# A change to a kernel

A Trainium2 kernel in raw Bass. Each change is traced through the code before it is run; then its result is given, and at the end why.

## The inputs

From the reference program:

~~~python
kernel_name = 'mk_adj_preln_d2_adj_r2_fd6dc4'
~~~

The reference program's inputs, by name, type and shape:

~~~text
x: float32 [8, 1024, 256]
adj: int32 [8, 1024, 1024]
L0_gnn_attn_w: float32 [3, 512]
L0_gnn_attn_b: float32 [3]
L0_gnn_W1: float32 [3, 256, 1024]
L0_gnn_b1: float32 [3, 1024]
L0_gnn_W2: float32 [3, 1024, 256]
L0_gnn_b2: float32 [3, 256]
L0_gnn_g1: float32 [3, 256]
L0_gnn_beta1: float32 [3, 256]
L0_gnn_g2: float32 [3, 256]
L0_gnn_beta2: float32 [3, 256]
L1_gnn_W: float32 [256, 256]
L1_gnn_a: float32 [512, 1]
~~~

## The kernel

This version passes the check below. Parts that the changes do not touch are left out, as marked.

~~~python
import math
from contextlib import ExitStack
import concourse.bass as bass
from concourse import mybir
P = 128
BATCH, N, D = 8, 1024, 256
LAYERS, FF = 3, 1024
NT = N // P
KD = D // P
FT = FF // P
HALF = N // 2
HT = NT // 2
# ... lines 13 to 16 left out
NF = 2 * FT
LAG = 2
GRING = 3
ORDER = [(0, 0), (1, 0), (0, 1), (1, 1), (0, 2), (2, 0), (0, 3), (1, 2), (2, 1), (3, 0), (1, 3), (2, 2),
         (3, 1), (4, 0), (2, 3), (3, 2), (4, 1), (5, 0), (3, 3), (4, 2), (5, 1), (6, 0), (4, 3), (5, 2),
         (7, 0), (6, 1), (7, 1), (6, 2), (7, 2), (5, 3), (6, 3), (7, 3)]
STEPS = len(ORDER)
STEP_OF = {gl: k for k, gl in enumerate(ORDER)}
RAW_AT = {0: 1, 3: 2, 7: 3, 11: 4, 15: 5, 19: 6, 23: 7}
GAT_AT = {5: 0, 8: 1, 12: 2, 16: 3, 20: 4, 24: 5, 28: 6, 29: 7}
LATE = {2, 3, 4, 26, 27, 28}
VERY_LATE = {1, 6, 24}
AHEAD = {11, 15, 19, 23}
END = 24
FREE_FB = {0, 7, 30, 31}
TAIL = {30, 31}
def is_gat(k):
    return ORDER[k][1] == LAYERS
# ... lines 35 to 38 left out
def variant(q):
    return "tail" if q in TAIL else "late" if q in LATE else "very late" if q in VERY_LATE else "ahead" if q in AHEAD else "early"
HALF_CARRY = {0, 7, 30, 31}
RB_CARRY = {0, 30, 31}
CARRY = {0} | {k for k in range(1, STEPS) if is_gat(k - 1) or k in VERY_LATE}
GAT_FFN_LATE = {5}
SUM_AT = {k if k in GAT_FFN_LATE else k + 1: g for k, g in GAT_AT.items() if g < 7}
MAX_FE = {2: (0,), 3: (1,), 4: (2,), 5: (3,), 6: (4,), 7: (5,), 8: (6,), 9: (7,)}
MAX_FC = {2: (0,), 3: (1,), 4: (2,), 5: (3,), 6: (4,), 7: (5, 6), 8: (7,)}
MAX_GX = {2: (0, 1), 3: (2, 3), 4: (4, 5), 5: (6, 7)}
# ... lines 49 to 55 stand in the diff
ALL16 = tuple(range(2 * NT))
TO12 = tuple(range(12))
# ... lines 58 to 61 left out
UNITS_FV = {19: (0, 1), 20: (2, 3), 21: (4, 5), 22: (6, 7), 23: (8, 9), END: (10, 11)}
UNITS_FG = {23: (0, 1), END: (2, 3, 4, 5, 6, 7)}
UNITS_FC = {11: (0, 1), 12: (2, 3), 13: (4, 5), 14: (6, 7), 15: (8, 9), 16: (10, 11), 17: (12, 13, 14, 15)}
# ... lines 65 to 73 stand in the diff
UNITS_G6 = {7: (0, 1), END: (2, 3, 4, 5, 6, 7)}
MAX_GL = {4: (0, 1), 5: (2, 3), 6: (4, 5), 7: (6, 7)}
UNITS_GL = {END: TO12}
# ... lines 77 to 88 stand in the diff
    q = k + 1
    if q >= STEPS:
        return dict(col=None, ct=None, s1=None, sj=None, row={}, units={}, shift={})
    v = variant(q)
    if q == 30:
        return dict(col=None, ct=0, s1=1, sj=1, row=MAX_TA, units=UNITS_TA, shift=SHIFT_TA)
    if q == 31:
        return dict(col=1, ct=2, s1=4, sj=3, row=MAX_TB, units=UNITS_TB, shift=SHIFT_TB)
    if q == 8:
        return dict(col=None, ct=1, s1=3, sj=5, r2=4, row=MAX_F8, units=UNITS_FE, shift=SHIFT_F8)
    if q == 7:
        return dict(col=None, ct=0, s1=1, sj=1, row=MAX_G6, units=UNITS_G6, shift=SHIFT_G6)
    if v == "ahead":
        return dict(col=None, ct=None, s1=None, sj=None, row={}, units=UNITS_GA, shift=SHIFT_GA)
    if v == "early":
        if is_gat(k - 1) and k - 1 in GAT_AT:
            return dict(col=None, ct=1, s1=2, sj=3, row=MAX_GL, units=UNITS_GL, shift=SHIFT_GL)
        if is_gat(k) and k in GAT_AT:
            return dict(col=None, ct=0, s1=1, sj=2, row=MAX_GX, units=UNITS_GE, shift=SHIFT_GE)
        if is_gat(k):
            return dict(col=None, ct=0, s1=2, sj=3, row=MAX_GE, units=UNITS_GE, shift=SHIFT_GE)
        if k in CARRY:
            return dict(col=None, ct=0, s1=1, sj=3, row=MAX_FD, units=UNITS_FE, shift=SHIFT_FE)
        if q + 1 in AHEAD:
            return dict(col=None, ct=0, s1=1, sj=2, row=MAX_FC, units=UNITS_FC, shift=SHIFT_FC)
        return dict(col=None, ct=0, s1=1, sj=2, row=MAX_FE, units=UNITS_FE, shift=SHIFT_FE)
# ... lines 115 to 127 stand in the diff
        return {0: (8, 9, 10, 11), 1: (12, 13), 2: (14, 15)}
    return {0: (12, 13), 1: (14, 15)}
def three_banks(q):
# ... lines 131 to 142 stand in the diff
    x_v = x.rearrange("b (t p) d -> b p t d", p=P)
    out_v = out.rearrange("b (t p) d -> b p t d", p=P)
    adj_v = adj.rearrange("b (t p) n -> b p t n", p=P)
    bb_scratch = nc.dram_tensor("bb_scratch", (LAYERS, D), f32).ap()
    w_scratch = nc.dram_tensor("w_scratch", (LAYERS, P, 4 * 2048), f16).ap()
    ctx = ExitStack()
    with ctx:
        def sb(name, shape, dt=f32):
            return ctx.enter_context(nc.sbuf_tensor(name, shape, dt))
        def ps(name, shape, dt=f32):
            return ctx.enter_context(nc.psum_tensor(name, shape, dt))
        def sem(name):
            return ctx.enter_context(nc.semaphore(name))
# ... lines 156 to 158 left out
        xx = sb("xx", [P, 3, NT, D + 2])
# ... lines 160 to 162 left out
        gT = sb("gT", [P, GRING, 2, HALF], f16)
# ... lines 164 to 169 left out
        aw = sb("aw", [P, LAYERS + 1, 2, D])
        ab = sb("ab", [P, LAYERS])
        nab = sb("nab", [P, LAYERS])
# ... lines 173 to 178 stand in the diff
        identb = sb("identb", [P, P], bf16)
        notib = sb("notib", [P, P], bf16)
        sel = sb("sel", [64, NT, P], bf16)
        sel8 = sb("sel8", [64, NT], bf16)
        cT = sb("cT", [64, P], bf16)
# ... lines 184 to 186 left out
        s1 = sb("s1", [P, NT])
# ... lines 188 to 210 left out
        v2, vn, va = (hTf[:, i * 4 * D:(i + 1) * 4 * D].bitcast(f32).rearrange("p (r d) -> p r d", r=2)
# ... lines 212 to 225 left out
        def row_bank(q):
            return FBB if q in FREE_FB else RB
# ... lines 228 to 235 left out
        FB = [FBB[:, i * HALF:(i + 1) * HALF] for i in range(2)]
        RB = ps("RB", [P, N])
        TH = ps("TH", [P, KD, 2 * P])
        TP = ps("TP", [P, KD, 2 * P])
# ... lines 240 to 245 stand in the diff
        aw0_ready = sem("aw0_ready")
# ... lines 247 to 271 left out
        ct_done = sem("ct_done")
# ... lines 273 to 289 left out
        wv_done = sem("wv_done")
        elu_exp = sem("elu_exp")
        elu_max = sem("elu_max")
# ... lines 293 to 309 left out
        cT_done = sem("cT_done")
        cc_done = sem("cc_done")
        x_done = sem("x_done")
# ... lines 313 to 316 left out
        ptl_done = sem("ptl_done")
# ... lines 318 to 323 stand in the diff
        mul_done = [sem(f"mul_done{i}") for i in range(2)]
# ... lines 325 to 329 left out
        LN1, LN2, LNR, LNG = range(4)
        def layer(k):
            return ORDER[k][1]
        def weight_loads(k):
            ls = [layer(i) for i in range(k + 1) if not is_gat(i)]
# ... lines 335 to 349 left out
        GAT_STEP = {g: STEP_OF[(g, 3)] for g in range(BATCH)}
        block = ctx.enter_context(nc.Block())
        @block.sync
        def _(sp):
# ... lines 354 to 365 left out
            def load_gb(gb, g, beta, l, s):
                sp.dma_start(gb[:, 0, :], g[l].partition_broadcast(P)).then_inc(s, 16)
                sp.dma_start(gb[:, 1, :], beta[l].partition_broadcast(P)).then_inc(s, 16)
# ... lines 369 to 424 left out
            def step(k):
# ... lines 426 to 432 left out
                if k in GAT_AT:
# ... lines 434 to 440 left out
                    else:
                        sp.wait_ge(nms_done, 8 * (GAT_STEP[5] + 1))
# ... lines 443 to 451 left out
                if k in RAW_AT:
                    r = RAW_AT[k]
                    if r >= 3:
                        sp.wait_ge(agg_done, 8 * GAT_STEP[r - 3] + 8)
# ... lines 456 to 490 left out
        def _(pool):
# ... lines 492 to 496 left out
            pool.memset(xx[:, :, :, D:D + 2], 1.0).then_inc(const_ready, 1)
# ... lines 498 to 513 left out
            def ln_rstd(kind, i, j):
                n = 4 * i + j + 1
                c = slice(2 * j, 2 * j + 2)
                pool.wait_ge(st_done[kind], 8 * i + 2 * j + 2)
                pool.tensor_scalar(ve[:, kind, c], mv[:, kind, c, 1], 1.0, EPS,
                                   op0=ALU.mult, op1=ALU.add).then_inc(eps_done[kind], 1)
                pool.tensor_scalar(ng[:, kind, c], mv[:, kind, c, 0], -1.0, 0.0,
                                   op0=ALU.mult, op1=ALU.add).then_inc(eps_done[kind], 1)
                pool.wait_ge(eps_done[kind], 2 * n)
                pool.tensor_tensor(out=rs[:, kind, c], in0=ve[:, kind, c], in1=mhalf[:, :], op=ALU.pow)\
                    .then_inc(pow_done[kind], 1)
                pool.wait_ge(pow_done[kind], n)
                pool.tensor_tensor(out=nb[:, kind, c], in0=ng[:, kind, c], in1=rs[:, kind, c],
                                   op=ALU.mult).then_inc(nb_done[kind], 1)
            def affine(kind, k, t):
                gb, s = ((gb1, gb1_ready), (gb2, gb2_ready))[kind]
                v = xc[:, k % 2, t, :]
                o = (v, xx[:, slot(k), t, 0:D])[kind]
# ... lines 532 to 537 stand in the diff
                    pool.wait_ge(norm_done[kind], n)
                pool.tensor_tensor(out=v, in0=v, in1=gb[:, 0, :], op=ALU.mult).then_inc(mul_done[kind], 1)
                pool.wait_ge(mul_done[kind], n)
                pool.tensor_tensor(out=o, in0=v, in1=gb[:, 1, :], op=ALU.add).then_inc(aff_done[kind], 1)
            def self_edges(g, t):
                pool.wait_ge(nm_done, 8 * g + t + 1)
                d = nm[:, g % 3, t, t * P:(t + 1) * P]
                pool.tensor_tensor(out=d, in0=d, in1=notib[:, :], op=ALU.mult).then_inc(dfix_done, 1)
            def x1_add(g, t):
                if t == 0:
                    pool.wait_ge(x1_ready, 16 * (g + 1))
                pool.wait_ge(aff_done[1], 8 * fi(STEP_OF[(g, 2)]) + t + 1)
# ... lines 550 to 557 stand in the diff
                ln_rstd(LN2, fi(k), 3)
                for t in range(HT, NT):
                    affine(LN2, k, t)
            def ffn_step(k):
                i = fi(k)
                raw, gat = RAW_AT.get(k), GAT_AT.get(k)
                def x1_pair(j):
                    if gat is not None:
# ... lines 566 to 569 left out
                low_first = not (k + 1 in VERY_LATE and raw is not None)
# ... lines 571 to 587 left out
                for n in range(NF):
# ... lines 589 to 596 left out
                    if n == 1:
# ... lines 598 to 601 left out
                        if k in GAT_FFN_LATE:
                            ln_rstd(LNG, gat, 2)
                            ln_rstd(LNG, gat, 3)
                    if raw is not None and early:
# ... lines 606 to 608 left out
                    if gat is not None and early and n in (1, 3, 5, 7):
                        ln_rstd(LNG, gat, n // 2)
                    if n == 12:
                        ln_rstd(LN2, i, 1)
# ... lines 613 to 619 stand in the diff
                if gat == 6:
                    node_sum(gat)
            def gat_step(k):
                g = ORDER[k][0]
                gat = GAT_AT.get(k)
                if gat is not None:
                    i = fi(k - 1)
                    ln_rstd(LN2, i, 2)
                    ln_rstd(LN2, i, 3)
                    for t in range(HT):
                        x1_add(gat, t)
                    affine(LN2, k - 1, 4)
                    affine(LN2, k - 1, 5)
                    final(g, 0)
                    affine(LN2, k - 1, 6)
# ... lines 635 to 654 left out
            def node_sum(g):
                acc = csum[:, g % 2, :]
                v = xx[:, g % 3, :, 0:D]
                for t in range(1, NT):
                    if t == 1 or t % 2 == 0:
                        pool.wait_ge(wv_done, 4 * g + t // 2 + 1)
                    if t > 1:
                        pool.wait_ge(part_done, 7 * g + t - 1)
                    pool.tensor_tensor(out=acc, in0=v[:, 0, :] if t == 1 else acc, in1=v[:, t, :],
                                       op=ALU.add).then_inc(part_done, 1)
            def biases():
# ... lines 666 to 668 left out
                pool.tensor_tensor(out=b2f, in0=b2f, in1=bef, op=ALU.add).then_inc(bb_done, 1)
            def gat_weight():
                gwf = hTf[:, 0:1024].bitcast(f32)
                gwh, gwl = (gw[:, i, :, :].rearrange("p k d -> p (k d)") for i in range(2))
                pool.tensor_scalar(gwf, gwf, W_SCALE, 0.0, op0=ALU.mult, op1=ALU.add).then_inc(gw_step, 1)
# ... lines 674 to 690 left out
        def _(act):
            def normalise(kind, k, t):
                i = fi(k) if kind in (LN1, LN2) else k
                act.wait_ge(nb_done[kind], 4 * i + t // 2 + 1)
# ... lines 695 to 702 left out
                act.activation(dst, src, ACT.Relu if kind in (LNR, LNG) else ACT.Identity,
                               bias=nb[:, kind, t:t + 1], scale=rs[:, kind, t:t + 1])\
                   .then_inc(norm_done[kind], 1)
# ... lines 706 to 708 left out
            def ht_high(k, j):
# ... lines 710 to 712 left out
                if j == 0 and k > 0 and is_gat(k - 1):
                    act.wait_ge(o_ready, 8 * (ORDER[k - 1][0] + 1))
                act.activation(hT[:, 0, :, 2 * P * j:2 * P * (j + 1)], TH[:, :, :], ACT.Copy)\
                   .then_inc(hth_done, 1)
            def gelu(k, n):
                i = NF * fi(k) + n
                f = n % FT
                act.wait_ge(f1_done, i + 1)
                if n == 0:
                    act.wait_ge(b1c_done, layer(k) + 1)
                src = FB[i % 2][:, :]
                act.activation(src, src, ACT.Gelu, bias=b1c[:, layer(k), f:f + 1], scale=1.0 / W_SCALE)\
                   .then_inc(gelu_done, 1)
                act.wait_ge(gelu_done, i + 1)
                if i >= GRING:
                    act.wait_ge(*second_done(i - GRING))
                act.activation(gT[:, i % GRING, 0, :], src, ACT.Copy).then_inc(ghi_done, 1)
            def exps(q, u):
                h, jt = divmod(u, NT)
                act.wait_ge(x_done, 16 * q + u + 1)
                v = pw[:, jt, h * HALF:(h + 1) * HALF]
                act.activation(v, v, ACT.Exp, bias=sj2[:, q % 2, jt:jt + 1]).then_inc(exp_done, 1)
            def r2_copy(q):
                act.wait_ge(row1_done, q + 1)
                if q > 0:
                    act.wait_ge(x_done, 16 * q)
                l = layer(q)
                if l < LAYERS:
                    act.activation(r2s[:, :], RB[:, :], ACT.Identity, bias=nab[:, l:l + 1],
                                   scale=-(1.0 - SLOPE)).then_inc(r2_done, 1)
                else:
                    act.activation(r2s[:, :], RB[:, :], ACT.Copy, scale=-(1.0 - SLOPE)).then_inc(r2_done, 1)
# ... lines 745 to 748 left out
            def gat_pair(g, j):
                act.wait_ge(pt_done, 4 * g + j + 1)
# ... lines 751 to 757 stand in the diff
                act.activation(vn[:, t % 2, :], vn[:, t % 2, :], ACT.Exp).then_inc(elu_exp, 1)
                act.activation(va[:, t % 2, :], v2[:, t % 2, :], ACT.Relu, scale=rden[:, t:t + 1])\
                   .then_inc(elu_max, 1)
            def piece_high(i):
# ... lines 762 to 765 left out
                if i % 2 == 0:
                    for kd in range(KD):
                        c = slice(kd * FF, (kd + 1) * FF)
                        ins = act.activation(hi[:, c], raw[:, c], ACT.Identity, bias=zero1[:, 0:1],
# ... lines 770 to 788 left out
            def closing(k):
                if k + 1 < STEPS:
# ... lines 791 to 803 left out
                    shifts(k, END)
                    done = [u for at, us in tabs["units"].items() if is_gat(k) and at < NT for u in us]
                    for u in range(len(done), NT):
                        exps(k + 1, u)
            def ffn_step(k):
# ... lines 809 to 812 left out
                for t in range(NT):
                    if k in HALF_CARRY:
                        for u in carried(k).get(t, ()):
                            exps(k, u)
                    if raw is not None and k + 1 in VERY_LATE and t % 2 == 1:
# ... lines 818 to 823 stand in the diff
                        r2_copy(k + 1)
                    shifts(k, t)
# ... lines 826 to 845 stand in the diff
                        piece_high(2 * k + n // 12)
                    if tabs["s1"] == 8 + n:
                        r2_copy(k + 1)
                    shifts(k, 8 + n)
                    if raw is not None and early and n in (5, 7, 8, 9):
                        normalise_pair(LNR, raw, (5, 7, 8, 9).index(n))
                    if k + 2 in AHEAD and n == 12:
                        r2_copy(k + 2)
                    if gat is not None and early:
# ... lines 855 to 858 left out
                        if n in (4, 6, 8, 10):
                            gat_pair(gat, n // 2 - 2)
# ... lines 861 to 942 left out
        def _(dve):
            col_count = [0]
            def statistics(kind, i, tiles, src):
                for t in tiles:
                    if 8 * i + t >= 2:
                        dve.wait_ge(st_done[kind], 8 * i + t - 1)
                    dve.bn_stats(st[:, kind, t % 2, :], src[:, t, 0:D]).then_inc(bs_done[kind], 1)
                for t in tiles:
                    dve.wait_ge(bs_done[kind], 8 * i + t + 1)
                    dve.bn_aggr(mv[:, kind, t, :], st[:, kind, t % 2, :]).then_inc(st_done[kind], 1)
# ... lines 953 to 965 left out
            def residual2(k, t):
# ... lines 967 to 971 left out
                ins = dve.scalar_tensor_tensor(out=v, in0=o, scalar=1.0 / W_SCALE, in1=v, op0=ALU.mult,
# ... lines 973 to 978 left out
            def scores(q, t):
                g, l = ORDER[q]
                src = xx[:, g % 3, t, 0:D]
                if l == 0:
                    dve.wait_ge(norm_done[LNR], 8 * g + t + 1)
                elif l == LAYERS:
                    dve.wait_ge(wv_done, 4 * g + t // 2 + 1)
                else:
                    dve.wait_ge(aff_done[1], 8 * fi(STEP_OF[(g, l - 1)]) + t + 1)
                n = scores_made[0]
                scores_made[0] += 1
                if n > 0:
                    dve.wait_ge(si_done, n)
                dve.tensor_tensor_reduce(out=junk[:, 0, :], in0=src, in1=aw[:, l, 0, :], scale=1.0,
                                         scalar=0.0, op0=ALU.mult, op1=ALU.add,
                                         accum_out=sc[:, q % 4, 1, t:t + 1]).then_inc(si_done, 1)
                if n > 0:
                    dve.wait_ge(sc_done, n)
                dve.tensor_tensor_reduce(out=junk[:, 1, :], in0=src, in1=aw[:, l, 1, :], scale=1.0,
                                         scalar=0.0, op0=ALU.mult, op1=ALU.add,
                                         accum_out=sc[:, q % 4, 0, t:t + 1]).then_inc(sc_done, 1)
            scores_made = [0]
            def col(ins):
# ... lines 1002 to 1016 left out
            def cT_copy(q):
                dve.wait_ge(ct_done, q + 1)
                dve.tensor_copy(cT[:, :], TPb[0:64, 0:P]).then_inc(cT_done, 1)
            def constants(q):
# ... lines 1021 to 1027 left out
                dve.wait_ge(col_step, col(ins))
# ... lines 1029 to 1054 left out
            def score(q, u):
# ... lines 1056 to 1059 left out
                dve.scalar_tensor_tensor(out=pw[:, jt, half], in0=r2s[:, half],
                                         scalar=sj8[:, q % 2, jt:jt + 1],
                                         in1=b,
                                         op0=ALU.max, op1=ALU.add).then_inc(x_done, 1)
# ... lines 1064 to 1068 left out
            def g_low(k, n):
                i = NF * fi(k) + n
                dve.wait_ge(ghi_done, i + 1)
                dve.tensor_tensor(out=gT[:, i % GRING, 1, :], in0=FB[i % 2][:, :], in1=gT[:, i % GRING, 0, :],
                                  op=ALU.subtract).then_inc(glo_odd if n % 2 else glo_even, 1)
# ... lines 1074 to 1089 left out
            def gat_edges(g):
# ... lines 1091 to 1094 left out
                for t in range(NT):
                    d = nm[:, g % 3, t, t * P:(t + 1) * P]
                    dve.scalar_tensor_tensor(out=d, in0=ident[:, :], scalar=dgm[:, t:t + 1], in1=d,
                                             op0=ALU.mult, op1=ALU.add).then_inc(dg_step, 1)
# ... lines 1099 to 1106 left out
            def elu_a(k, t):
# ... lines 1108 to 1116 left out
                dve.scalar_tensor_tensor(out=den[:, t:t + 1], in0=e, scalar=float(N), in1=o[:, D:D + 1],
                                         op0=ALU.mult, op1=ALU.add).then_inc(den_done, 1)
                dve.scalar_tensor_tensor(out=v2[:, t % 2, :], in0=csum[:, g % 2, :], scalar=e,
                                         in1=o[:, 0:D], op0=ALU.mult, op1=ALU.add)\
                   .then_inc(ob_free, 1)
                dve.wait_ge(den_done, n)
                dve.reciprocal(rden[:, t:t + 1], den[:, t:t + 1]).then_inc(rden_done, 1)
                dve.wait_ge(rden_done, 8 * k + t + 1)
# ... lines 1125 to 1137 stand in the diff
                               nm2[:, 6144:8192].bitcast(f16))
                if i % 2 == 0:
                    for kd in range(KD):
                        c = slice(kd * FF, (kd + 1) * FF)
                        ins = dve.scalar_tensor_tensor(out=lo[:, c], in0=raw[:, c], scalar=g1s[:, 1 + i // 2, kd:kd + 1],
                                                       in1=hi[:, c], op0=ALU.mult, op1=ALU.subtract)
                else:
                    ins = dve.scalar_tensor_tensor(out=lo, in0=raw, scalar=W_SCALE, in1=hi, op0=ALU.mult,
# ... lines 1146 to 1165 left out
            def prepare(k, at):
                tabs = prep_tables(k)
                tile_scores(k, at)
                if tabs["col"] == at:
                    columns(k + 1)
                if tabs["ct"] == at:
                    cT_copy(k + 1)
                    constants(k + 1)
                mask_rows(k + 1, tabs["row"].get(at, ()))
# ... lines 1175 to 1192 left out
            def ffn_step(k):
# ... lines 1194 to 1196 left out
                for t in range(NT):
                    if t in (4, 6):
                        ht_low(k, t // 2 - 2)
                    if t == 7:
                        prepare(k, 7)
                        g_low(k, 0)
                    residual1(k, t)
                    if t < 7:
                        prepare(k, t)
                    for u in carried(k).get(t, ()):
                        score(k, u)
                    if raw is not None and not early:
                        if t % 2 == 0:
                            raw_statistics(raw, t // 2)
                        edges(raw, t)
                    if k == 0 and t in (3, 5, 6):
# ... lines 1213 to 1221 stand in the diff
                        if n == 0:
                            gat_statistics(gat, 2)
                            gat_statistics(gat, 3)
                        if n in (1, 5):
                            ht_low(k, 2 + n // 5)
                        if n in (1, 2, 3, 5):
# ... lines 1228 to 1235 stand in the diff
                        ht_low(k, 2 + n // 4)
                    if k < 2 and n == 7:
# ... lines 1238 to 1240 left out
                    if n == 8:
# ... lines 1242 to 1247 stand in the diff
                            columns(k + 2)
# ... lines 1249 to 1252 left out
                    if n == 14 and k in SUM_AT and k not in GAT_FFN_LATE:
                        gat_sum(SUM_AT[k])
# ... lines 1255 to 1258 left out
                    if raw is not None:
                        if not early:
                            if n < 4:
                                scores(RAW_STEP[raw], 2 * n)
# ... lines 1263 to 1265 left out
                        else:
# ... lines 1267 to 1271 left out
                            if n >= 8:
                                scores(RAW_STEP[raw], n - 8)
                    if gat is not None and early:
# ... lines 1275 to 1280 left out
                        if n == 13 and gat == 6:
# ... lines 1282 to 1289 stand in the diff
                if k in GAT_FFN_LATE:
                    unit_scores(k, END)
                for t in range(HT, NT):
                    residual2(k, t)
                if k not in GAT_FFN_LATE:
                    unit_scores(k, END)
                statistics2(k, 2)
                statistics2(k, 3)
                if k in GAT_FFN_LATE:
# ... lines 1299 to 1301 left out
                if k + 2 in AHEAD:
                    mask_rows(k + 2, MAX_AHEAD[END])
                elif nxt is not None and k + 3 not in AHEAD:
                    if k in GAT_FFN_LATE:
                        scores(nxt, 0)
                        scores(nxt, 1)
                    scores(nxt, 2)
                    scores(nxt, 3)
            def gat_step(k):
                gat = GAT_AT.get(k)
                for t in range(NT):
# ... lines 1313 to 1323 stand in the diff
                    if k == 30 and t < 2:
                        scores(31, 4 + 2 * t)
                        scores(31, 5 + 2 * t)
                    prepare(k, t)
                    if not early_units:
                        for u in carried(k).get(t, ()):
                            score(k, u)
                    for u in prep_tables(k)["units"].get(t, ()):
                        score(k + 1, u)
                    if k == 29 and t == 3:
# ... lines 1334 to 1340 stand in the diff
                    for t in range(HT):
                        scores(GAT_STEP[gat], t)
                    return
                if k == 6:
                    finish(k)
                    tile_scores(k, END)
# ... lines 1347 to 1350 left out
            def w0_low(m):
# ... lines 1352 to 1354 left out
                if m < KD:
                    dve.scalar_tensor_tensor(out=wb[:, 1, c], in0=raw[:, c], scalar=g1s[:, 0, m:m + 1],
                                             in1=wb[:, 0, c], op0=ALU.mult, op1=ALU.subtract).then_inc(w0_lo, 1)
# ... lines 1358 to 1366 left out
            dve.memset(zero1[:, :], 0.0).then_inc(zero_done, 1)
# ... lines 1368 to 1373 left out
            for j in range(NT // 2):
                scores(0, 2 * j)
                scores(0, 2 * j + 1)
                if j == 1:
                    dve.wait_ge(wct_done, 1)
                    dve.tensor_copy(wc[:, :], THf[:, 0:LAYERS * (FT + 2 * KD)]).then_inc(wc_done, 1)
                    dve.wait_ge(wc_done, 1)
                    dve.tensor_scalar(g1s[:, :, :], g1c, W_SCALE, None, ALU.mult).then_inc(g1s_done, 1)
# ... lines 1382 to 1390 left out
            dve.wait_ge(aw_ready, 16 * LAYERS)
# ... lines 1392 to 1397 left out
        def _(pe):
            th_after, tp_after = [], []
# ... lines 1400 to 1430 left out
            def transpose_h(k, j):
                pe.wait_ge(norm_done[LN1], 8 * fi(k) + 2 * j + 2)
                if th_after:
                    pe.wait_ge(*th_after[-1])
# ... lines 1435 to 1485 left out
            def transpose_c(q):
# ... lines 1487 to 1491 left out
                tp_after.append((cT_done, q + 1))
            def spread(v, done, bank):
                for t in range(NT):
                    ins = mm(bank[:, t * P:(t + 1) * P], sel[32 * v:32 * v + 32, t, :],
                             cT[32 * v:32 * v + 32, :], True, True)
# ... lines 1497 to 1502 stand in the diff
            def spread_sj(q):
                if q in FREE_FB:
                    if q == 0:
                        pe.wait_ge(cT_done, 1)
                    else:
                        pe.wait_ge(max_done, 8 * q)
                        pe.wait_ge(glo_even, NF // 2 * fi(q))
                        pe.wait_ge(glo_odd, NF // 2 * fi(q))
                else:
                    pe.wait_ge(r2_done, q + 1)
                spread(0, rowj_done, row_bank(q))
            def unit(q, u):
                h, jt = divmod(u, NT)
                b = score_bank(q, u)
                if u == 0 and q in FREE_FB:
                    pe.wait_ge(r2_done, q + 1)
                elif u == 0:
# ... lines 1520 to 1522 left out
                if b == "TH" and th_after:
# ... lines 1524 to 1535 stand in the diff
                ins.then_inc(mt_done, 1)
                if b == "TH":
                    th_after.append((x_done, 16 * q + u + 1))
                elif b == "TP":
                    tp_after.append((x_done, 16 * q + u + 1))
            def gat_transpose(g, j):
# ... lines 1542 to 1546 left out
                                           ident[:, :])
                ins.then_inc(pt_done, 1)
# ... lines 1549 to 1557 stand in the diff
                        mm(o, v[:, 0, kd, rows], gw[:, 0, kd, :], kd == 0, False)
# ... lines 1559 to 1565 stand in the diff
                else:
                    pe.wait_ge(wv_done, 4 * g + 4)
# ... lines 1568 to 1570 left out
                else:
                    for jt in range(NT):
                        ins = mm(TPf[:, 0:D], onesf[:, :], xx[:, g % 3, jt, 0:D], jt == 0, jt == NT - 1)
                ins.then_inc(cs_done, 1)
                tp_after.append((csc_done, g + 1))
            def prepare(k, at):
                tabs = prep_tables(k)
                if tabs["ct"] == at:
                    transpose_c(k + 1)
                if tabs["s1"] == at:
                    spread_s1(k + 1)
                if tabs["sj"] == at:
                    spread_sj(k + 1)
                for u in tabs["units"].get(at, ()):
                    unit(k + 1, u)
            def ffn_step(k):
                gat = GAT_AT.get(k)
                early = gat is not None and k not in GAT_FFN_LATE
                for t in range(NT):
# ... lines 1590 to 1596 left out
                    prepare(k, t)
# ... lines 1598 to 1601 left out
                for n in range(NF):
                    prepare(k, 8 + n)
                    if k + 2 in AHEAD:
# ... lines 1605 to 1607 left out
                            spread_s1(k + 2)
# ... lines 1609 to 1616 stand in the diff
                        transpose_h(k, 3)
                    if k < 2 and n == 6:
                        bias_product(1 + k)
                    if early and n in (6, 8, 10, 12):
                        gat_product(gat, (n - 6) // 2)
                    if early and n in (3, 5, 7, 9):
                        gat_transpose(gat, (n - 3) // 2)
                    if k in SUM_AT and n == (14 if k in GAT_FFN_LATE else 13):
                        gat_colsum(SUM_AT[k])
                    if n + LAG < NF:
                        hidden(k, n + LAG)
                    second(k, n)
                prepare(k, END)
            def gat_step(k):
# ... lines 1631 to 1639 stand in the diff
                        if t >= 4:
                            gat_transpose(gat, t - 4)
# ... lines 1642 to 1645 left out
                if gat is not None:
                    gat_product(gat, 3)
                prepare(k, END)
# ... lines 1649 to 1651 left out
            n = LAYERS * (FT + 2 * KD)
            pe.wait_ge(rows_ready, 16 * 3)
            pe.transpose(THf[:, 0:n], st1[0:n, 1920:2048], ident[0:n, 0:n]).then_inc(wct_done, 1)
# ... lines 1655 to 1669 left out
def kernel(**inputs):
# ... lines 1671 to 1676 left out
    for name in _INS:
        a = _np.ascontiguousarray(inputs[name])
        arrays[f"in_{name}"] = a
        args.append(nc.dram_tensor(f"in_{name}", a.shape, _mybir.dt.from_np(a.dtype),
                                   kind="ExternalInput").ap())
# ... lines 1682 to 1685 left out
~~~

## The check

Each version is built for the chip and then run in the instruction-level simulator with its race detector on. The run must end, and the outputs must be finite and agree with the reference within bounds. A version can fail by a data race, a semaphore race, a deadlock, NaN or inf, wrong values, a read of memory that it has not written, or a refusal by the build. The simulator fills memory that was never written with NaN and refuses most reads of bytes that still belong to an earlier tile. The race detector takes semaphore waits and drains, with what follows from them, as order. Queue order serves between TensorE's matmuls and transposes, except in the row-tile case below; on another engine it does not order a compute instruction's write after an earlier compute instruction's read, whatever the distance. It also counts as data races, when nothing orders them, two engines on one PSUM bank and 32-partition quadrant, reads included; two matmuls from different row tiles of one tiling mode into one bank and quadrant; and two Pool instructions in which different Q7 cores both read or both write the same 16 partitions, the cores being counted from each operand's start partition. A wait on an engine's compute instruction covers its earlier compute instructions. Most reads of SBUF or PSUM bytes last written under another tensor's name are refused, padding included.

## Change 1, to the kernel above

~~~diff
--- before.py
+++ after.py
@@ -49,7 +49,7 @@
 MAX_FD = {3: (0, 1), 4: (2,), 5: (3, 4), 6: (5,), 7: (6, 7)}
 MAX_FL = {7: (0, 1), 8: (2, 3), 9: (4,), 10: (5, 6), 11: (7,)}
 MAX_FV = {15: (0, 1), 16: (2, 3), 17: (4, 5), 18: (6, 7)}
-MAX_FG = {19: (0, 1), 20: (2, 3), 21: (4, 5), 22: (6, 7)}
+MAX_FG = {20: (0, 1), 21: (2, 3), 22: (4, 5), 23: (6, 7)}
 MAX_GE = {3: (0,), 4: (1, 2), 5: (3, 4), 6: (5, 6), 7: (7,)}
 MAX_AHEAD = {21: (0,), 22: (1, 2), 23: (3, 4), END: (5, 6, 7)}
 ALL8 = tuple(range(NT))
@@ -65,9 +65,9 @@
 MAX_TA = {1: (0,), 2: (1, 2), 3: (3, 4), 4: (5,), 5: (6,), 6: (7,)}
 SHIFT_TA = {4: (0, 1), 5: (2, 3), END: (4, 5, 6, 7)}
 UNITS_TA = {6: (0, 1), 7: (2, 3), END: (4, 5, 6, 7)}
-MAX_TB = {3: (0,), 4: (1, 2), 5: (3, 4), 6: (5, 6), 7: (7,)}
-SHIFT_TB = {6: (0, 1), 7: (2, 3), END: (4, 5, 6, 7)}
-UNITS_TB = {7: (0, 1), END: (2, 3, 4, 5, 6, 7)}
+MAX_TB = {3: (0, 1, 2, 3), 4: (4, 5), 5: (6, 7)}
+SHIFT_TB = {4: (0, 1), 5: (2, 3), 6: (4, 5), 7: (6, 7)}
+UNITS_TB = {6: (0, 1), 7: (2, 3), END: (4, 5, 6, 7, 8, 9, 10, 11)}
 MAX_F8 = {5: (0, 1), 6: (2, 3), 7: (4, 5), 8: (6,), 9: (7,)}
 MAX_G6 = {2: (0,), 3: (1, 2, 3), 4: (4,), 5: (5, 6), 6: (7,)}
 SHIFT_G6 = {4: (0, 1), 5: (2, 3), END: (4, 5, 6, 7)}
@@ -77,12 +77,12 @@
 SHIFT_GL = {6: (0, 1), 7: (2, 3), END: (4, 5, 6, 7)}
 UNITS_GE = {END: TO12}
 UNITS_GA = {4: (0, 1), 5: (2, 3), 6: (4, 5), 7: (6, 7), END: (8, 9, 10, 11)}
-SHIFT_FE = {6: (0, 1), 7: (2, 3), 11: (4,), 12: (5,), 13: (6,), 14: (7,)}
+SHIFT_FE = {6: (0, 1), 7: (2,), 10: (3,), 11: (4,), 12: (5,), 13: (6,), 14: (7,)}
 SHIFT_F8 = {7: (0,), 8: (1,), 9: (2,), 10: (3,), 12: (4, 5), 13: (6, 7)}
 SHIFT_FL = {10: (0, 1), 11: (2, 3), 13: (4,), 14: (5,), 15: (6,), 16: (7,)}
 SHIFT_FV = {18: (0, 1), 19: (2, 3), 20: (4, 5), 21: (6, 7)}
-SHIFT_FG = {21: (0, 1), 22: (2, 3), END: (4, 5, 6, 7)}
-SHIFT_FC = {6: (0, 1), 7: (2, 3), 10: (4,), 11: (5,), 12: (6,), 13: (7,)}
+SHIFT_FG = {22: (0, 1), 23: (2, 3), END: (4, 5, 6, 7)}
+SHIFT_FC = {6: (0, 1), 7: (2,), 10: (3,), 11: (4,), 12: (5,), 13: (6,), 14: (7,)}
 SHIFT_GE = {6: (0, 1), 7: (2, 3), END: (4, 5, 6, 7)}
 SHIFT_GA = {0: (0, 1), 1: (2, 3), 2: (4, 5), 3: (6, 7)}
 def prep_tables(k):
@@ -115,13 +115,17 @@
     if v == "late":
         return dict(col=3, ct=4, s1=5, sj=6, row=MAX_FL, units=UNITS_FL, shift=SHIFT_FL)
     if k in GAT_FFN_LATE:
-        return dict(col=15, ct=16, s1=17, sj=18, row=MAX_FG, units=UNITS_FG, shift=SHIFT_FG)
+        return dict(col=16, ct=17, s1=18, sj=19, row=MAX_FG, units=UNITS_FG, shift=SHIFT_FG)
     if not is_gat(k):
         return dict(col=None, ct=12, s1=13, sj=14, row=MAX_FV, units=UNITS_FV, shift=SHIFT_FV)
     return dict(col=END, ct=END, s1=END, sj=END, row={END: ALL8}, units={END: TO12}, shift={END: ALL8})
 def carried(k):
     if k not in CARRY:
         return {}
+    if k == 30:
+        return {1: (8, 9, 10, 11), 2: (12, 13, 14, 15)}
+    if k == 31:
+        return {0: (12, 13, 14, 15)}
     if k in HALF_CARRY:
         return {1: (8, 9, 10, 11), 2: (12, 13), 3: (14, 15)}
     if k - 1 in GAT_FFN_LATE:
@@ -131,12 +135,16 @@
     return q > 0 and q not in CARRY and not is_gat(q - 1) and q - 1 not in GAT_AT
 def score_bank(q, u):
     if q in RB_CARRY:
+        if q == 30 and u > 11:
+            return ("TH", "R1", "R0", "TH")[u - 12]
         return ("TH", "TP")[u % 2] if u in (8, 9, 12, 13) else ("R0", "R1")[u % 2]
     if q in CARRY and u in (8, 9, 12, 13, 14, 15):
         return ("TH", "TP")[u % 2]
     if three_banks(q):
         return ("R0", "R1", "TH")[u % 3]
     return ("R0", "R1")[u % 2]
+def same_bank(q, u):
+    return max((v for v in range(u) if score_bank(q, v) == score_bank(q, u)), default=None)
 def build(nc, x, adj, attn_w, attn_b, W1, b1, W2, b2, g1, beta1, g2, beta2, gatW, gata, out):
     f32, f16, bf16, i32 = mybir.dt.float32, mybir.dt.float16, mybir.dt.bfloat16, mybir.dt.int32
     ALU, ACT = mybir.AluOpType, mybir.ActivationFunctionType
@@ -173,6 +181,7 @@
         wc = sb("wc", [P, LAYERS * (FT + 2 * KD)])
         g1s = sb("g1s", [P, LAYERS, KD])
         zero1 = sb("zero1", [P, 1])
+        warm1 = sb("warm1", [P, 1])
         onesf = sb("onesf", [P, P])
         gw = sb("gw", [P, 2, KD, D], f16)
         ident = sb("ident", [P, P])
@@ -240,6 +249,8 @@
         THf = TH[:, :, :].rearrange("p a b -> p (a b)")
         TPf = TP[:, :, :].rearrange("p a b -> p (a b)")
         TPb = TPf.bitcast(bf16)
+        def product_bank(g, j):
+            return RB[:, HALF * (j % 2):HALF * (j % 2 + 1)] if g == 0 else THf
         BANK = {"TH": THf, "TP": TPf, "R0": RB[:, 0:HALF], "R1": RB[:, HALF:N]}
         const_ready = sem("const_ready")
         aw_ready = sem("aw_ready")
@@ -318,6 +329,7 @@
         csc_done = sem("csc_done")
         elu_min = sem("elu_min")
         elu_sum = sem("elu_sum")
+        less_one = sem("less_one")
         eps_done = [sem(f"eps_done{i}") for i in range(4)]
         pow_done = [sem(f"pow_done{i}") for i in range(4)]
         nb_done = [sem(f"nb_done{i}") for i in range(4)]
@@ -532,6 +544,10 @@
                 n = 8 * fi(k) + t + 1
                 if t == 0:
                     pool.wait_ge(s, 32 * (fi(k) + 1))
+                    if kind == LN2 and layer(k) == LAYERS - 1:
+                        pool.tensor_scalar(gb[:, 1, :], gb[:, 1, :], 1.0, -1.0, op0=ALU.mult, op1=ALU.add)\
+                            .then_inc(less_one, 1)
+                        pool.wait_ge(less_one, ORDER[k][0] + 1)
                 if kind == LN1:
                     pool.wait_ge(ht_done, 4 * fi(k) + t // 2 + 1)
                 else:
@@ -550,8 +566,12 @@
                 v = x1_of(g)[:, t, :]
                 pool.tensor_tensor(out=v, in0=v, in1=xx[:, g % 3, t, 0:D], op=ALU.add).then_inc(x1_done, 1)
             def final(g, t):
-                pool.wait_ge(elu_sum, 8 * g + t + 1)
+                n = 8 * g + t + 1
                 v = x1_of(g)[:, t, :]
+                pool.wait_ge(elu_exp, n)
+                pool.tensor_tensor(out=v, in0=v, in1=vn[:, t % 2, :], op=ALU.add).then_inc(elu_sum, 1)
+                pool.wait_ge(elu_max, n)
+                pool.wait_ge(elu_sum, n)
                 pool.tensor_tensor(out=v, in0=v, in1=va[:, t % 2, :], op=ALU.add).then_inc(o_ready, 1)
             def tail(k):
                 ln_rstd(LN2, fi(k), 2)
@@ -613,7 +633,7 @@
                     if n == 13:
                         affine(LN2, k, 0)
                         affine(LN2, k, 1)
-                    if n == (9 if k in GAT_FFN_LATE else 5) and k in SUM_AT:
+                    if n == (9 if k in GAT_FFN_LATE else 7) and k in SUM_AT:
                         node_sum(SUM_AT[k])
                 affine(LN2, k, 2)
                 affine(LN2, k, 3)
@@ -751,7 +771,7 @@
                 act.activation(xgT_of(g, j)[:, 0, :, :], TP[:, :, :], ACT.Copy).then_inc(pth_done, 1)
             def gat_values(g, j):
                 act.wait_ge(wh_done, 4 * g + j + 1)
-                act.activation(xx[:, g % 3, 2 * j:2 * j + 2, 0:D], THf[:, :].rearrange("p (a d) -> p a d", a=2),
+                act.activation(xx[:, g % 3, 2 * j:2 * j + 2, 0:D], product_bank(g, j).rearrange("p (a d) -> p a d", a=2),
                                ACT.Copy, scale=1.0 / W_SCALE).then_inc(wv_done, 1)
             def elu(g, t):
                 act.wait_ge(elu_min, 8 * g + t + 1)
@@ -818,6 +838,8 @@
                         normalise_pair(LNR, raw, t // 2)
                     if t in (4, 6):
                         ht_high(k, t // 2 - 2)
+                    if t == 6:
+                        act.activation(warm1[:, :], zero1[:, :], ACT.Gelu)
                     if t in (2, 4, 6):
                         normalise_pair(LN1, k, t // 2 - 1)
                     if tabs.get("r2", tabs["s1"]) == t and (t > 1 or k in CARRY):
@@ -826,20 +848,21 @@
                     if t == 7 and k in GAT_FFN_LATE:
                         normalise_pair(LNG, gat, 0)
                 for n in range(NF):
-                    if n != 2 or k in GAT_FFN_LATE:
+                    if n != 2:
                         gelu(k, n)
                     if n == 1:
                         ht_high(k, 2)
-                        if k not in GAT_FFN_LATE:
-                            gelu(k, 2)
+                        if k in GAT_FFN_LATE:
+                            gat_pair(gat, 0)
+                        gelu(k, 2)
                         normalise_pair(LN1, k, 3)
                     if k in GAT_FFN_LATE:
-                        if n in (1, 2, 3, 5):
+                        if n in (2, 3, 5):
                             gat_pair(gat, (1, 2, 3, 5).index(n))
                         if n in (1, 2, 3):
                             normalise_pair(LNG, gat, n)
-                        if n in (2, 3, 5, 6):
-                            gat_values(gat, (2, 3, 5, 6).index(n))
+                        if n in (3, 4, 5, 7):
+                            gat_values(gat, (3, 4, 5, 7).index(n))
                     if n == (4 if k in GAT_FFN_LATE else 3):
                         ht_high(k, 3)
                     if k < 2 and n in (5, 12):
@@ -1125,13 +1148,6 @@
                 dve.wait_ge(ob_free, bank_uses(k) + t + 1)
                 dve.tensor_scalar(vn[:, t % 2, :], v2[:, t % 2, :], rden[:, t:t + 1], 0.0, ALU.mult,
                                   ALU.min).then_inc(elu_min, 1)
-            def elu_b(k, t):
-                n = 8 * ORDER[k][0] + t + 1
-                dve.wait_ge(elu_exp, n)
-                dve.wait_ge(elu_max, n)
-                dve.scalar_tensor_tensor(out=va[:, t % 2, :], in0=vn[:, t % 2, :], scalar=-1.0,
-                                         in1=va[:, t % 2, :], op0=ALU.add, op1=ALU.add)\
-                   .then_inc(elu_sum, 1)
             def piece_low(i):
                 dve.wait_ge(piece_hi, i + 1)
                 raw, hi, lo = (nm2[:, 0:4096].bitcast(f32), nm2[:, 4096:6144].bitcast(f16),
@@ -1213,9 +1229,8 @@
                         w0_low((3, 5, 6).index(t))
                     if k in GAT_FFN_LATE and t in (5, 6):
                         gat_statistics(gat, t - 5)
+                g_low(k, 1)
                 for n in range(NF):
-                    if n > 0:
-                        g_low(k, n)
                     if k == 0 and n == 1:
                         w0_low(3)
                     if k in GAT_FFN_LATE:
@@ -1228,8 +1243,8 @@
                             gat_low(gat, (1, 2, 3, 5).index(n))
                         if n == 6:
                             gat_edges(gat)
-                        if n in (3, 4, 6, 7):
-                            j = (3, 4, 6, 7).index(n)
+                        if n in (4, 5, 6, 8):
+                            j = (4, 5, 6, 8).index(n)
                             scores(GAT_STEP[gat], 2 * j)
                             scores(GAT_STEP[gat], 2 * j + 1)
                     if n in (1, 4) and k not in GAT_FFN_LATE:
@@ -1242,6 +1257,8 @@
                         for t in range(HT):
                             residual2(k, t)
                     unit_scores(k, 8 + n)
+                    if 1 <= n < NF - 1:
+                        g_low(k, n + 1)
                     prepare(k, 8 + n)
                     if k + 2 in AHEAD:
                         if n == 8:
@@ -1282,8 +1299,8 @@
                             gat_edges(7)
                         if n >= 8:
                             scores(GAT_STEP[gat], n - 8)
-                    if k + 2 in AHEAD and n in (1, 3, 5, 7):
-                        scores(k + 2, n // 2)
+                    if k + 2 in AHEAD and n in (4, 5, 6, 7):
+                        scores(k + 2, n - 4)
                     if nxt is not None and n >= 14 and k + 2 not in AHEAD and k + 3 not in AHEAD \
                             and k not in GAT_FFN_LATE:
                         scores(nxt, n - 14)
@@ -1313,11 +1330,9 @@
                     if gat is not None and t >= 5:
                         gat_low(gat, t - 5)
                     elu_a(k, t)
-                    if t >= 1:
-                        elu_b(k, t - 1)
                     if gat is not None and t in (1, 2, 4, 5):
                         gat_statistics(gat, (1, 2, 4, 5).index(t))
-                    early_units = (k == 6 and t == 2) or (k in HALF_CARRY and t != 2)
+                    early_units = (k == 6 and t == 2) or (k in HALF_CARRY and (t != 2 or k == 30))
                     if early_units:
                         for u in carried(k).get(t, ()):
                             score(k, u)
@@ -1334,7 +1349,6 @@
                         gat_sum(6)
                     if k == 30 and t == 6:
                         gat_sum(7)
-                elu_b(k, NT - 1)
                 if gat is not None:
                     gat_low(gat, 3)
                     finish(k)
@@ -1497,6 +1511,8 @@
                 ins.then_inc(done, 1)
             def spread_s1(q):
                 pe.wait_ge(cT_done, q + 1)
+                if q == GAT_STEP[0]:
+                    pe.wait_ge(wv_done, 4)
                 if q > 0:
                     pe.wait_ge(x_done, 16 * q - (4 if q - 1 in CARRY and q - 1 not in RB_CARRY else 0))
                 spread(1, row1_done, RB)
@@ -1524,12 +1540,8 @@
                     pe.wait_ge(*th_after[-1])
                 elif b == "TP":
                     pe.wait_ge(*tp_after[-1])
-                elif three_banks(q):
-                    if u >= 3:
-                        pe.wait_ge(x_done, 16 * q + u - 2)
-                elif u >= 2:
-                    ring = (10, 11, 14, 15) if q in RB_CARRY else (10, 11) if q in CARRY else ()
-                    pe.wait_ge(x_done, 16 * q + (u - 3 if u in ring else u - 1))
+                elif same_bank(q, u) is not None:
+                    pe.wait_ge(x_done, 16 * q + same_bank(q, u) + 1)
                 for i in range(HT):
                     ins = mm(BANK[b][:, i * P:(i + 1) * P], nms[:, HT * h + i, jt * P:(jt + 1) * P],
                              identb[:, :], True, True)
@@ -1549,9 +1561,14 @@
                 tp_after.append((ptl_done, 4 * g + j + 1))
             def gat_product(g, j):
                 pe.wait_ge(ptl_done, 4 * g + j + 1)
-                pe.wait_ge(*th_after[-1])
+                if g > 0:
+                    pe.wait_ge(*th_after[-1])
+                elif j < 2:
+                    pe.wait_ge(x_done, 16 * GAT_STEP[0])
+                else:
+                    pe.wait_ge(wv_done, j - 1)
                 for i in range(2):
-                    o = THf[:, i * D:(i + 1) * D]
+                    o = product_bank(g, j)[:, i * D:(i + 1) * D]
                     rows = slice(i * P, (i + 1) * P)
                     for kd in range(KD):
                         v = xgT_of(g, j)
@@ -1559,7 +1576,8 @@
                         mm(o, v[:, 0, kd, rows], gw[:, 1, kd, :], False, False)
                         ins = mm(o, v[:, 1, kd, rows], gw[:, 0, kd, :], False, kd == KD - 1)
                 ins.then_inc(wh_done, 1)
-                th_after.append((wv_done, 4 * g + j + 1))
+                if g > 0:
+                    th_after.append((wv_done, 4 * g + j + 1))
             def gat_colsum(g):
                 if g < 7:
                     pe.wait_ge(part_done, 7 * g + 7)
@@ -1609,8 +1627,8 @@
                         if n == 12:
                             spread_sj(k + 2)
                     if k in GAT_FFN_LATE:
-                        if n in (1, 2, 4, 5):
-                            gat_product(gat, (1, 2, 4, 5).index(n))
+                        if n in (2, 3, 4, 6):
+                            gat_product(gat, (2, 3, 4, 6).index(n))
                         if n in (0, 1, 2, 4):
                             gat_transpose(gat, (0, 1, 2, 4).index(n))
                     if n == (3 if k in GAT_FFN_LATE else 2):
@@ -1631,9 +1649,12 @@
                 gat = GAT_AT.get(k)
                 for t in range(NT):
                     aggregate(k, t)
-                    prepare(k, t)
+                    if k != 30 or t != 2:
+                        prepare(k, t)
                     for u in carried(k).get(t, ()):
                         unit(k, u)
+                    if k == 30 and t == 2:
+                        prepare(k, t)
                     if gat is not None:
                         if t >= 5:
                             gat_product(gat, t - 5)
~~~

### Trace

1. Hunks in order.
- MAX_FG, MAX_TB, SHIFT_TB, UNITS_TB, SHIFT_FE, SHIFT_FG, SHIFT_FC: stage keys. The late table becomes `col=16, ct=17, s1=18, sj=19`.
- `carried`: special cases for 30 and 31. `score_bank`: q=30, u 12 to 15. `same_bank`: new wait rule for banks.
- `warm1`: SBUF [P,1]. `product_bank`: RB halves for g=0. `less_one`: new semaphore.
- Pool `affine`: beta2 minus 1 at layer 2. Pool `final`: two adds; DVE `elu_b` goes.
- Pool: `node_sum` stage 7 instead of 5. ACT: Gelu warm-up; reordered pairs and values.
- DVE: `g_low` order, GAT score stages, AHEAD score stages, early units for k=30.
- PE: `wv_done` wait in `spread_s1`, product waits, product stages, order at k=30, t=2.

2. Value of the moved minus one. Old: va = (exp − 1) + relu, then v += va. New: beta2 − 1 enters xx at layer 2, `x1_add` carries it into v, and `final` adds exp and relu. The sum agrees. Does the shifted layer output reach anything else? `scores` for l == LAYERS waits on `wv_done`, so it reads GAT values. How LNG takes its statistics is left out; if it reads this sum, a constant shift over D cancels in mean and variance.

3. `less_one`. Layer-2 steps occur in graph order 0 to 7 (steps 4, 7, 11, 15, 19, 23, 27, 28), so `ORDER[k][0] + 1` counts 1 to 8. The beta write follows `pool.wait_ge(s, 32 * (fi(k) + 1))`, which implies a load per FFN step, so the subtraction does not compound. The add reads gb after the `less_one` wait. The operands are SBUF fp32, legal on Pool.

4. `final` and the removed `elu_b`. The removed block took waits on `elu_exp` and `elu_max`; both are now in `final`. First add: waits `elu_exp` n, reads vn, increments `elu_sum`. Second: waits `elu_max` n and `elu_sum` n, reads va, increments `o_ready`. Each count runs 8*g+t+1 as before.
Could DVE rewrite vn at t+2 under Pool's read? `elu_a`'s opening waits are left out. ACT `elu` has only `elu_min` ahead of its va write, so the passing code must already order Pool's va read of t−2 before the rewrite; its visible route is through `elu_min`, hence through DVE. That same Pool add now follows the vn add, so the order carries over.

5. `warm1`: ACT alone writes it, nobody reads it. zero1 is written by an early DVE memset; ACT waits on later DVE work (normalisation through Pool's `st_done` wait) before t=6, and such a wait covers earlier DVE instructions.

6. `g_low`: tile 0 at t=7, tile 1 before the loop, tiles 2 to 15 at n=1 to 14. Fifteen plus one, no repeat. Does tile 1 block? `gelu(k,1)` needs hidden 1, issued in advance under LAG=2. PE n=0 needs tile 0 only, PE n=1 needs tile 1. No cycle. In step n, DVE needs gelu n+1, whose hidden came at PE n−1 after `g_low` n−1.

7. k=5, gat 0, by hand. PE n=0: transpose 0. ACT n=1: pair 0, then gelu 2. DVE n=1: low 0. PE n=1: transpose 1. PE n=2: product 0, transpose 2. ACT n=2: pair 1; n=3: pair 2, values 0. DVE n=4: scores 0 and 1 on `wv_done` 1. PE n=3: product 1; n=4: product 2 waits `wv_done` 1; n=6: product 3 waits 2. ACT values 3 at n=7; DVE n=8 scores 6 and 7, then `columns(6)` at stage 16. Each waits only on an earlier stage or on work preceding it.
Could pair 2 overwrite xgT under product 0, if the buffer is a ring of two? Pair 2 waits `pt_done` 3, from a transpose queued after product 0 on PE, and a wait covers earlier instructions. Pair 3 likewise follows product 1.

8. RB for g=0. Steps 0 to 5 of scores give x_done 96 = 16*6, the value product 0 and 1 wait for. Bank halves alternate; products 2 and 3 wait for values 0 and 1. `spread_s1(6)` waits `wv_done` 4 before rewriting RB. PE on one half and ACT on the other are different banks, which the PSUM page of the Trainium skill allows.

9. `same_bank` against the old ring: q in CARRY, u=10 finds 6, count 7; old u−3 is 7. RB_CARRY u=14 finds 10. Three banks: u−3, count u−2. u=1 finds none, as before. All agree.

10. k=30. Carried 8 to 11 at t=1, 12 to 15 at t=2 in TH, R1, R0, TH. Unit 13 finds 11, unit 14 finds 10, unit 15 waits on x_done for 12. DVE scores these before `cT_copy(31)` at t=2 (early units), and PE issues them before `transpose_c`. The two orders match, so no hang. `spread_s1(31)` waits x_done 496, all sixteen.

11. q=31: units 0 to 11 inside step 30, 12 to 15 carried at t=0. Who issues exps 8 to 11? `closing` stops at NT. The FFN path uses `carried` for HALF_CARRY; ACT's `gat_step` is left out. If it did the same and nothing else issued these four, they would be missing and the exp count would fall short. The printed lines do not settle this.

12. MAX_FG now has (6, 7) at 23, and UNITS_FG keeps (0, 1) at 23. On DVE `unit_scores(k, 8 + n)` stands before `prepare(k, 8 + n)`. If `unit_scores` takes the units of its own stage, and PE's unit 0 waits for all maxima because rows sit in RB, score 0 would wait for maxima queued behind it: a hang. Both bodies are left out. The GAT step scores the units of its stage by an inline loop, not by this helper, which suggests that the helper lags. This stays open.

13. Shift tables: FE, FC and FG still cover tiles 0 to 7, each shift after its maximum (FG 22 after 20, 23 after 21). AHEAD scores at n=4 to 7 precede `columns(k + 2)` at n=8. `node_sum` at 7 still precedes `gat_colsum` at 13.

14. Weighing. No printed line closes a fault. The two open points, steps 11 and 12, would both be hangs and rest on unseen bodies. The riskiest new access is Pool's read of vn in `final`, closed by `pool.wait_ge(elu_exp, n)` before it and by the ordering inferred in step 4 after it. The forecast is a pass, with a hang as the main alternative.

Verdict before the run: it passes the check (chance of passing: 58 in 100).

### Result

The version failed with a data race.

~~~text
RaceCondition: Single-core race (core 0)
WRITE(cT) without proper synchronization with prior op READ(cT) which is PE instruction #12330, but this WRITE is only synchronized with PE instructions through #12320.
Prior Instruction I-34184 :  PE Matmult out=[dt.float32@FBB_set+128:[[1024, 128], [1, 128]]] in=[dt.bfloat16@cT_set:[[128, 32], [1, 128]], dt.bfloat16@sel_set+128:[[1024, 32], [1, 128]]] start_tensor_calc=True stop_tensor_calc=True tile_size=(32, 128) tile_position=(0, 0) 
Current Instruction I-19174 : DVE TensorCopy wait:S[ct_done]>=32 out=[dt.bfloat16@cT_set:[[128, 64], [1, 128]]] in=[dt.bfloat16@TP_set:[[1024, 64], [1, 128]]]  update:S[cT_done]++1
~~~

## Trying a fix

The message sets `cT_copy(31)` on DVE, whose wait `ct_done >= 32` covers PE through #12320, against PE #12330, a matmul that reads `cT[0:32]` into `FBB`. That is tile 1 of `spread_sj(31)`: stage 3 of step 30, after `transpose_c(31)` at stage 2 and before `spread_s1(31)` at stage 4. For q = 31 `spread_sj` waits for `max_done` 248 and the `glo` counts, none of which follows `cT_copy(31)`. The old order hid this: unit 13 stood after `transpose_c(31)` in bank TP and so waited for `tp_after[-1]`, `(cT_done, 32)`. The change issues units 12 to 15 before it and puts 13 in R1. The spread needs its own `cT_done` wait, which leaves the new order and banks alone. For q = 7 and 30 `spread_s1` waits first, and q = 0 has its wait.

~~~diff
--- before.py
+++ after.py
@@ -1522,4 +1522,5 @@
                         pe.wait_ge(cT_done, 1)
                     else:
+                        pe.wait_ge(cT_done, q + 1)
                         pe.wait_ge(max_done, 8 * q)
                         pe.wait_ge(glo_even, NF // 2 * fi(q))
~~~

`spread_sj(31)` now follows `cT_copy(31)`, so it reads the new constants. No cycle shows: the copy stands at stage 2 on DVE, behind scores 12 to 15, and PE has issued those units and `transpose_c(31)` before stage 3. For q = 7 and 30 the same count was already waited for. The remaining risk is a later fault that this race hid, above all exps 8 to 11 of step 31, whose issue rests on left-out lines. Chance of passing: 77 in 100.

The patched version passed the check.

The pass confirms that the missing order was the copy's before this spread, and that no deadlock follows. The patched version was not run on a chip. The added `pe.wait_ge(cT_done, q + 1)` cures the fault: PE holds the spread until `cT` is written, which its operands require, and gives up none of the change. For q = 7 and 30 the wait adds nothing. Putting unit 13 back in TP behind `transpose_c(31)` would mend it too, but only with its score also put back behind `cT_copy(31)` on DVE, since otherwise the two engines would wait for each other; that takes back part of the change.

## Why change 1 failed

A read of data that another engine writes must be ordered after that write: for instance by a wait on the write or on a later compute instruction of the writing engine, placed before the read on its own queue or reached through the waits of other engines. The check demands it, and the Trainium skill's architecture page calls unsynchronised access by independent engines a real hazard. Before the change only a bank wait, there for another purpose, protected this read. A chip (not run) could spread step 30's constants.

The trace in hindsight. Step 10 missed the race. It saw that PE issues units 12 to 15 "before `transpose_c`" and concluded "The two orders match, so no hang", testing the move only for deadlock and for `spread_s1(31)`. It never visited `spread_sj(31)`, which runs one stage earlier. The printed `sj=3`, `s1=4` and the `else` branch of `spread_sj`, with no `cT_done`, showed the gap.

Step 9's counts hold, but it compared only same-bank waits, not the TP wait lost when unit 13 changed bank. Steps 11 and 12 left possible hangs open; the patched version keeps both places unchanged and ran to the end, so neither hangs there. Step 14's "No printed line closes a fault" was false, since the printed table and `spread_sj` already showed this one, and it named the wrong access, Pool's read of vn, as the riskiest.

To carry over. When a change moves work to another bank or past an instruction that appends to a list of pending waits such as `tp_after`, list what the lost wait also ordered, and check that every later reader of that data is still ordered after its write.
